# A change to a kernel

A Trainium2 kernel in raw Bass. Each change is traced through the code before it is run; then its result is given, and at the end why.

## The inputs

The reference program's inputs, by name, type and shape:

~~~text
x: float32 [100000, 32]
src: int32 [25000]
dst: int32 [25000]
edge_attr_10: float32 [25000, 10]
edge_attr_3: float32 [25000, 3]
edge_weight: float32 [25000]
L0_gnn_W1: float32 [10, 16]
L0_gnn_W2: float32 [16, 896]
L1_gnn_Wq: float32 [4, 32, 32]
L1_gnn_Wk: float32 [4, 32, 32]
L1_gnn_Wv: float32 [4, 32, 32]
L1_gnn_Wout: float32 [32, 32]
~~~

## The kernel

This version passes the check below. Parts that the changes do not touch are left out, as marked.

~~~python
import numpy as np
import concourse.bass as bass
from concourse import mybir
from contextlib import ExitStack
F32 = mybir.dt.float32
I32 = mybir.dt.int32
BF16 = mybir.dt.bfloat16
F16 = mybir.dt.float16
ALU = mybir.AluOpType
ACT = mybir.ActivationFunctionType
AX = mybir.AxisListType.X
P = 128
FEAT = 32
EMB = 10
HID = 16
MOUT = 8
HEADS = 4
EPS = 1e-5
TANH_GAIN = 1.593
ROW_GAIN = 4096.0
W2_TOP = 16384.0
PW_S = 0.17677669529663687
PW_V = 0.25
BIG = float(1 << 20)
FAR = 1.0e30
STEP_FAR = 200.0
def build_gnn(nc, x, src, dst, attr10, attr3, weight, W1, W2, Wq, Wk, Wv, Wout, out):
    N = x.shape[0]
    E = src.shape[0]
    GA = 7
    T = -(-E // P)
    T = -(-T // (4 * GA)) * (4 * GA)
    TAIL = E - (P - 1) * T
    NG = T // GA
    SC = 4 * MOUT
    VU = 2 * MOUT
    OG = 3 * MOUT
    OUTS = 2 * OG
    ROW = FEAT + MOUT
    NR = 2 * GA
    SLOTS = 3
    UNITS = 5
    KU = 2 * SLOTS * VU
    TURNS = 3
    BY_ACT = (2, 5)
    BY_DVE = tuple(t for t in range(GA) if t not in BY_ACT)
    NDV = len(BY_DVE)
    NACT = len(BY_ACT)
    FIRST = 3
    CH = 7
    NCH = TURNS * GA // CH
    DP = 124
    RPP = N // DP
    DR = -(-RPP // NG)
    ND = NG
    DLAST = RPP - (ND - 1) * DR
    DREM = N - DP * RPP
    assert 0 < TAIL <= T and NG % 2 == 0 and GA % 2 == 1 and NCH % 2 == 1 and T % GA == 0 and 0 < DLAST < DR and DREM <= DP and HEADS == 4
    assert N <= 4 * 25600 and TURNS * GA == CH * NCH and TURNS * 2 == UNITS + 1
    HALF = T // 2
    CT = 14
    NCHUNK = T // CT
    PAIRS = CT // 2
    assert NCHUNK * CT == T and CT % 2 == 0 and HALF <= P and 2 * T <= 512
    NONE_ROW = P * T
    rs = nc.dram_tensor("run_sums", [P * T + P, FEAT], F32, kind="Internal").ap()
    src_cols = nc.dram_tensor("src_by_columns", [T, P], F32, kind="Internal").ap()
    NP = NG // 2
    SLICE1 = {g: d for d, g in enumerate(range(-1, NG - 4, 2))}
    GAP = (len(SLICE1), len(SLICE1) + 1)
    NB = 4
    BW = NB * GA
    NBLK = NG // NB
    S1 = NG // CT
    C1 = S1 + 5
    STEPS = NCHUNK - C1
    D2 = len(SLICE1) + 2
    PER = -(-(ND - D2) // NBLK)
    DRAIN = 3
    assert NBLK * NB == NG and STEPS == NBLK and S1 * CT == NG and PER == 2
    def slices_of(j):
        return range(D2 + j * PER, min(D2 + (j + 1) * PER, ND))
    MARKS = (0, 10, 18, NG - 2, NG)
    SPREADS = (1, CT + 1)
    assert len(SPREADS) == S1
    LEAD1 = 4
    AHEAD = 23
    HF = HEADS * FEAT
    F1 = FEAT + 1
    ctx = ExitStack()
    with ctx:
        def sb(name, shape, dt=F32):
            return ctx.enter_context(nc.sbuf_tensor(name, shape, dt))
        def pb(name, cols=512):
            return ctx.enter_context(nc.psum_tensor(name, [P, cols], F32))
        def sem(name):
            return ctx.enter_context(nc.semaphore(name))
        def part(area, at, *dims, parts=P):
            n = int(np.prod(dims))
            v = area[0:parts, at:at + n]
            names = "abcd"[:len(dims)]
            return v.rearrange(f"p ({' '.join(names)}) -> p {' '.join(names)}", **dict(zip(names, dims))) \
                if len(dims) > 1 else v
# ... lines 104 to 137 left out
        n = TURNS * GA * P // 2
        assert n <= 2 * HEADS * F1 * (GA + 1)
        stackT = [part(agg, at, n, parts=KU).bitcast(F16).rearrange("c (u e) -> c u e", e=P),
                  part(turned_area, 0, n, parts=KU).bitcast(F16).rearrange("c (u e) -> c u e", e=P)]
# ... lines 142 to 151 left out
        at += 2 * FIRST * (HID // 2) * OG
        assert at <= T * FEAT
        hflat = hrow.rearrange("p t u c -> p (t u) c")
        assert ROW * 2 == UNITS * VU
        prod = part(h1d_area, 0, 2 * GA, HID, OG)
        at = 2 * GA * HID * OG
# ... lines 158 to 160 left out
        at += 2 * FEAT * (GA + 1)
        assert at <= T * FEAT
        sameT = sb("sameT", [P, 2, FEAT, GA + 1])
        vmix = sb("vmix", [P, GA, MOUT, 3])
# ... lines 165 to 180 left out
        at += (GA + 1) * HEADS * F1
        assert at <= 16 * T
        at = 0
        decay = part(run_flat, at, 2, HEADS * F1, GA + 1)
# ... lines 185 to 214 left out
        at += 2 * HEADS * FEAT
        assert at <= T * FEAT
        numer = part(turned_area, 0, 2, HEADS * F1, GA + 1)
        late = sb("steps_and_stats", [P, CT * P // 2 + 4 * T])
# ... lines 219 to 292 left out
        at += 2 * P
        assert at <= T * FEAT
        at = 0
        w2s = part(h1d_area, at, HID, OG, parts=SC)
# ... lines 297 to 310 left out
        at += FEAT
        assert at <= 2 * GA * HID * OG
        small = pb("small")
        turn = [pb("turnA"), pb("turnB")]
        tens = [pb("tens0", 1024), pb("tens1", 1024)]
        sums = pb("sums")
# ... lines 317 to 320 left out
        early_parts = small[:, P + GA * HID + T:P + GA * HID + T + S1 * CT]
        assert P + GA * HID + T + S1 * CT <= 512
        is_last_p = part(small, 0, T)
        holds_p = part(small, T, T)
        at = 2 * T
        dsum_p = part(small, at, DR, parts=DP)
        at += DR
        drec_p = part(small, at, DR, parts=DP)
# ... lines 329 to 389 left out
        s_half = sem("first_tiles_halved")
# ... lines 391 to 393 left out
        s_vmix = sem("outputs_read_by_vector")
        s_tanh = sem("gates_ready")
# ... lines 396 to 453 left out
        def pieces_of(n):
            return ((0, 112), (112, n))
        def edge_loads(eng, dest, source, s):
            w = 1 if len(source.shape) == 1 else source.shape[1]
            flat = source if w == 1 else source.rearrange("e c -> (e c)")
            for a, b in pieces_of(P - 1):
                v = flat[a * T * w:b * T * w].rearrange("(p n) -> p n", p=b - a)
                eng.dma_start(dest[a:b, 0:T * w], v).then_inc(s, 16)
            v = flat[(P - 1) * T * w:E * w].rearrange("(p n) -> p n", p=1)
            eng.dma_start(dest[P - 1:P, 0:TAIL * w], v).then_inc(s, 16)
        def cols(ap, g, n=GA):
            return ap[:, g * n:(g + 1) * n]
        def past(g, n):
            return g > n
        def fits(g):
            return g < NG
        def spread(ap, axis, dims):
            full = [slice(None)] * (len(ap.shape) + 1)
            full[axis] = None
            return ap[tuple(full)].to_broadcast(dims)
        def tile_read(g, t):
            if t in BY_ACT:
                return None, g * NACT + (BY_ACT.index(t) + 1)
            return g * NDV + (BY_DVE.index(t) + 1), None
        N_LOADS = 2 * 3 + 2 + GA + 3 + 1
        N_STACKS = 4 * SLOTS
        rs_rows = rs[0:P * T, :].rearrange("(p t) f -> p t f", p=P)
        @block.sync
        def _(sp):
# ... lines 483 to 500 left out
            def rows_of(d):
                return DLAST if d == ND - 1 else DR
            def slice_of(rows, d, n):
                return rows[:, d * (DR * FEAT):(d * DR + n) * FEAT]
            def load(d):
                n = rows_of(d)
                if d > 1:
                    sp.wait_ge(s_dout[d % 2], d // 2 * 16)
                sp.dma_start(xin[0:DP, d % 2, 0:n, :].rearrange("p r f -> p (r f)"), slice_of(xrows, d, n)
                             ).then_inc(s_xl[d % 2], 16)
                if n == DLAST:
                    sp.dma_start(xin[0:DREM, d % 2, DLAST, :], x[DP * RPP:N, :]).then_inc(s_xl[d % 2], 16)
            def store(d):
                n = rows_of(d)
                sp.wait_ge(s_ddone, d + 1)
                sp.dma_start(slice_of(orows, d, n), xin[0:DP, d % 2, 0:n, :].rearrange("p r f -> p (r f)")
                             ).then_inc(s_dout[d % 2], 16)
                if n == DLAST:
                    sp.dma_start(out[DP * RPP:N, :], xin[0:DREM, d % 2, DLAST, :]).then_inc(s_dout[d % 2], 16)
            def store_runs(i):
                a, b = MARKS[i] * GA, MARKS[i + 1] * GA
                sp.wait_ge(s_runc, MARKS[i + 1])
                sp.dma_start(rs_rows[:, a:b], run[:, a:b]).then_inc(s_rs, 16)
# ... lines 524 to 532 left out
            def spread_src(c):
                rows = src_flat[:, c * (CT * P):(c + 1) * (CT * P)]
                sp.dma_start(vb[:, :], rows.to_broadcast([P, CT * P])).then_inc(s_vb, 16)
            spread_src(0)
            sp.wait_ge(s_w2p, 1)
            for place, which in enumerate((0, 1, 0)):
                for u in range(2):
                    rows = slice((u * SLOTS + place) * VU, (u * SLOTS + place + 1) * VU)
                    sp.dma_start(w_s[rows, :, :], w2s_part[u * VU:(u + 1) * VU, which]).then_inc(s_w2, 16)
                    sp.dma_start(w_v[rows, :, u * MOUT:(u + 1) * MOUT], w2v_part[:, which]).then_inc(s_w2, 16)
            for g in range(-1, NG):
                if g in SLICE1:
                    store(SLICE1[g])
                    load(SLICE1[g] + 2)
                if g in SPREADS:
                    c = SPREADS.index(g) + 1
# ... lines 549 to 552 left out
            store_runs(len(MARKS) - 2)
            for c in range(S1 + 1, C1 + 1):
                sp.wait_ge(s_S, c)
                spread_src(c)
# ... lines 557 to 564 left out
            load(GAP[1] + 2)
            for j in range(NBLK):
                if C1 + j + 1 < NCHUNK:
                    sp.wait_ge(s_S, C1 + j + 1)
                    spread_src(C1 + j + 1)
                for d in slices_of(j):
                    store(d)
                    if d + 2 < ND:
# ... lines 573 to 576 left out
        def _(pool):
# ... lines 578 to 606 left out
            for t in range(T):
                g = t // GA
                if t % GA == 0 and g >= LEAD1:
                    pool.wait_ge(s_cen, g - LEAD1 + 1)
                paced(t)
                for side, idx in enumerate((idx_s, idx_d)):
                    nc.gpsimd.indirect_dma_start(
                        xs[:, t, side, :], None, x, bass.IndirectOffsetOnAxis(ap=idx[:, t:t + 1], axis=0)
# ... lines 615 to 632 left out
            def scatter(g):
                pool.wait_ge(s_orow, g + 1)
                for t in range(g * GA, (g + 1) * GA):
                    nc.gpsimd.indirect_dma_start(
                        out, bass.IndirectOffsetOnAxis(ap=sidx[:, t:t + 1], axis=0), aggr[:, t, :], None,
                        bounds_check=N - 1, oob_is_err=False
                    ).then_inc(s_osc, 16)
# ... lines 640 to 650 left out
        def _(act):
            act.wait_ge(s_wz, 1)
            loads = []
            def load(dest, source):
                act.dma_start(dest, source).then_inc(s_wl, 16)
                loads.append(1)
            w2_rows = W2.rearrange("j (i u w) -> i u j w", i=7, w=MOUT)
            WA_S, WB_S, WA_G, WB_G, WC, WD, WE = range(7)
            load(w2d, w2_rows[WD])
            load(w2e, w2_rows[WE])
            for rows, plan in ((slice(0, VU), (WA_S, WA_G, WC)), (slice(VU, SC), (WB_S, WB_G, WE))):
                for col, which in enumerate(plan):
                    load(w2s[rows, :, col * MOUT:(col + 1) * MOUT], w2_rows[which])
            for t in range(GA):
                load(w1bd[t * EMB:(t + 1) * EMB, t * HID:(t + 1) * HID], W1)
            for a, w in enumerate((Wq, Wk, Wv)):
                load(wqk[:, a, :], w.rearrange("h f o -> (h f) o"))
            load(wout, Wout)
            assert len(loads) == N_LOADS
            act.wait_ge(s_vsq, 1)
            nc.scalar.activation(length, length2, ACT.Sqrt).then_inc(s_vstd, 1)
# ... lines 672 to 684 left out
            def square(n):
                act.wait_ge(s_cen, n + 1)
                nc.scalar.activation(sqr, cen, ACT.Square).then_inc(s_sq, 1)
                nc.scalar.activation(cen, cen, ACT.Relu).then_inc(s_pos, 1)
            def deviation(n):
                act.wait_ge(s_var, n + 1)
                nc.scalar.activation(stat[:, 2, :], stat[:, 1, :], ACT.Sqrt, bias=eps_row[:, 0:1],
                                     scale=1.0 / (FEAT * ROW_GAIN ** 2)).then_inc(s_std, 1)
            def dense_square(d):
                act.wait_ge(s_dcen, d + 1)
                nc.scalar.activation(dsqr[0:DP], dcen[0:DP], ACT.Square).then_inc(s_dsq, 1)
            def dense_deviation(d):
                act.wait_ge(s_dvar, d + 1)
                nc.scalar.activation(dstat[0:DP, 2, :], dstat[0:DP, 1, :], ACT.Sqrt, bias=eps[0:DP, 0:1],
                                     scale=1.0 / FEAT).then_inc(s_dstd, 1)
            def stage_emb(n):
                nc.scalar.copy(embB[:], cols(emb, n)).then_inc(s_embB, 1)
            def take_emb(n):
                act.wait_ge(s_embT, n + 1)
                nc.scalar.copy(embT[:], small[0:GA * EMB, 0:P]).then_inc(s_embS, 1)
            def hidden(n, b):
                act.wait_ge(s_hps, n + 1)
                if past(n, 1):
                    act.wait_ge(s_tfree, (n - 1) * NDV)
                nc.scalar.activation(hid[:, b].rearrange("p t j -> p (t j)"), small[:, P:P + GA * HID], ACT.Relu,
                                     scale=hid_gain[:, 0:1]).then_inc(s_hid, 1)
            def first_parts(n):
                act.wait_ge(s_h, n + 1)
                nc.scalar.copy(slots[:, :, 0:2, :], spread(hflat, 2, [P, UNITS * GA, 2, VU])).then_inc(s_hi, 1)
            def turned(n, b, chunks):
                for c in chunks:
                    act.wait_ge(s_turn, n * NCH + (c + 1))
                    nc.scalar.copy(stackT[b][:, c * CH:(c + 1) * CH, :].rearrange("c u e -> c (u e)"),
                                   turn[(b + c) % 2][0:KU, :].bitcast(F16)[:, 0:CH * P]).then_inc(s_turned, 1)
            def multiply(g, b, t):
                act.wait_ge(s_tens, g * GA + (t + 1))
                if past(g, 0):
                    if t < FIRST:
                        act.wait_ge(s_half, g)
                    else:
                        act.wait_ge(s_sumB, g)
                bank = tens[(b + t) % 2][:, :].rearrange("p (a c) -> p a c", a=2)
                for j in range(HID):
                    last = nc.scalar.activation(prod[:, 2 * t:2 * t + 2, j, :], bank[:, :, j * OG:(j + 1) * OG],
                                                ACT.Copy, scale=hid[:, b, t, j:j + 1])
                last.then_inc(s_tact, 1)
            def flags(g, b):
                if past(g, 1):
                    act.wait_ge(s_run, g - 1)
                nc.scalar.copy(sameT[:, b, :, 1:], cols(same, g)[:, None, :].to_broadcast([P, FEAT, GA])
                               ).then_inc(s_same, 1)
            def gates(g):
                act.wait_ge(s_vmix, g + 1)
                nc.scalar.activation(gate[:, 0], outs[:, :, 0:VU], ACT.Tanh).then_inc(s_tanh, 1)
            def count_early(t):
                act.wait_ge(s_diff1, t + 1)
                nc.scalar.activation(below[:, t % 4], early_in, ACT.Sigmoid, bias=bias_q[:, t:t + 1], scale=256.0,
                                     accum_out=greater[:, t:t + 1]).then_inc(s_cnt1, 1)
            def keep_run(g, b):
                act.wait_ge(s_run, g + 1)
                nc.scalar.copy(cols(run, g), runT[:, b, :, 1:].rearrange("p f t -> p t f")).then_inc(s_runc, 1)
# ... lines 746 to 754 left out
            turned(0, 0, range(2))
            dense_square(0)
            square(1)
            turned(0, 0, range(2, NCH))
            deviation(1)
            dense_deviation(0)
            def group(k, b):
                g = k * 2 + b
                next1, next2 = fits(g + 1), fits(g + 2)
                if next1:
                    take_emb(g + 1)
                if next2:
                    stage_emb(g + 2)
                multiply(g, b, BY_ACT[0])
                if next1:
                    first_parts(g + 1)
                if next2:
                    square(g + 2)
                if g in SLICE1:
                    dense_square(SLICE1[g])
                if past(g, 0):
                    gates(g - 1)
                if next1:
                    hidden(g + 1, 1 - b)
                    turned(g + 1, 1 - b, range(1))
                multiply(g, b, BY_ACT[1])
                if next1:
                    turned(g + 1, 1 - b, range(1, 2))
                if next2:
                    deviation(g + 2)
                if g in SLICE1:
                    dense_deviation(SLICE1[g])
                if past(g, 0):
                    keep_run(g - 1, 1 - b)
                flags(g, b)
                if next1:
                    turned(g + 1, 1 - b, range(2, NCH))
                count_early(g)
            group(0, 0)
            act.wait_ge(s_free0, 1)
            act.wait_ge(s_srcD, 32)
            act.wait_ge(s_gbd, 16 * 8)
            group(0, 1)
            for k in range(1, NP - 1):
                group(k, 0)
                group(k, 1)
            group(NP - 1, 0)
            group(NP - 1, 1)
            gates(NG - 1)
            keep_run(NG - 1, 1)
            def compare(c, pairs):
                of = cols(bias_q, c, CT)
                to = cols(greater, c, CT)
                for i in pairs:
                    act.wait_ge(s_diff, (c - S1) * PAIRS + (i + 1))
                    bank = found_in[i % 2]
                    for j in range(2):
                        t = 2 * i + j
                        last = nc.scalar.activation(below[:, t % 4], bank[:, j * T:(j + 1) * T], ACT.Sigmoid,
                                                    bias=of[:, t:t + 1], scale=256.0, accum_out=to[:, t:t + 1])
                    last.then_inc(s_cnt, 1)
            for c in range(S1, C1):
                compare(c, range(PAIRS))
                if c - S1 < len(GAP):
                    dense_square(GAP[c - S1])
                    dense_deviation(GAP[c - S1])
            def dst_square(j):
                act.wait_ge(s_dc, j + 1)
                nc.scalar.activation(cols(run, j, BW), cols(h1d, j, BW), ACT.Square)
                nc.scalar.activation(cols(h1d, j, BW), cols(h1d, j, BW), ACT.Relu).then_inc(s_dq, 1)
            def dst_deviation(j):
                act.wait_ge(s_dv, j + 1)
                nc.scalar.activation(cols(stat_d[:, 2, :], j, BW), cols(stat_d[:, 2, :], j, BW), ACT.Sqrt,
                                     bias=eps[:, 0:1], scale=1.0 / FEAT).then_inc(s_dd, 1)
            for j in range(NBLK):
                first, *more = slices_of(j)
                dense_square(first)
                dst_square(j)
                dense_deviation(first)
                dst_deviation(j)
                compare(C1 + j, range(4))
                for d in more:
                    dense_square(d)
                    dense_deviation(d)
                compare(C1 + j, range(4, PAIRS))
            def src_square(g, b):
                act.wait_ge(s_bc, g + 1)
                if past(g, 1):
                    act.wait_ge(s_bv, g - 1)
                nc.scalar.activation(q1s[:, b], c1s[:, b], ACT.Square)
                nc.scalar.activation(cols(aggr, g), c1s[:, b], ACT.Relu).then_inc(s_bq, 1)
            def src_deviation(g):
                act.wait_ge(s_bv, g + 1)
                nc.scalar.activation(cols(stat_d[:, 3, :], g), cols(stat_d[:, 3, :], g), ACT.Sqrt, bias=eps[:, 0:1],
                                     scale=1.0 / FEAT).then_inc(s_bd, 1)
            def take_turned(g, b):
                act.wait_ge(s_hdT, g + 1)
                if past(g, 1):
                    act.wait_ge(s_y, g - 1)
                nc.scalar.copy(rowsT[:, b, 0, :], turn[0][:, 0:2 * P])
                nc.scalar.copy(rowsT[0:3 * FEAT, b, 1, :], turn[0][0:3 * FEAT, 2 * P:4 * P]).then_inc(s_hdS, 1)
            def segment_steps(g, b):
                nc.scalar.copy(far_run[:, b, :, 1:], cols(same_far, g)[:, None, :].to_broadcast([P, HEADS, GA])
                               ).then_inc(s_far, 1)
            def exponentials(g, b):
                act.wait_ge(s_sm, g + 1)
                nc.scalar.activation(share[:, b, :, 1:], below_max, ACT.Exp)
                nc.scalar.activation(decay[:, b, HF:, 1:], max_step, ACT.Exp)
                nc.scalar.activation(decay[:, b, 0:HF, 1:].rearrange("p (h f) t -> p h f t", h=HEADS),
                                     spread(max_step, 2, [P, HEADS, FEAT, GA]), ACT.Exp)
                nc.scalar.copy(cols(max_all.rearrange("p h t -> p t h"), g),
                               max_run[:, b, :, 1:].rearrange("p h t -> p t h")).then_inc(s_e, 1)
            def first_segments(g, b):
                act.wait_ge(s_num, g + 1)
                for t in range(GA):
                    last = nc.scalar.activation(
                        head_rows[:, t, :], numer[:, b, :, 1 + t], ACT.Copy,
                        scale=last_of_first[:, g * GA + t:g * GA + t + 1])
                last.then_inc(s_hb, 1)
            def take_out(g):
                act.wait_ge(s_osum, g + 1)
                nc.scalar.copy(cols(aggr, g).rearrange("p t f -> p (t f)"), out_rows).then_inc(s_orow, 1)
                if fits(g + 1):
                    nc.scalar.copy(head_rows[:, GA, :], head_sum).then_inc(s_hkeep, 1)
# ... lines 879 to 905 left out
        def _(pe):
# ... lines 907 to 936 left out
            def turn_emb(n):
                pe.wait_ge(s_embB, n + 1)
                if past(n, 0):
                    pe.wait_ge(s_embS, n)
                if past(n, 1):
                    pe.wait_ge(s_cnt1, n - 1)
                nc.tensor.transpose(small[0:GA * EMB, 0:P], embB[:].rearrange("p t c -> p (t c)"), ident[:]
                                    ).then_inc(s_embT, 1)
            def hidden_product(n):
                pe.wait_ge(s_embS, n + 1)
                if past(n, 0):
                    pe.wait_ge(s_hid, n)
                nc.tensor.matmul(small[:, P:P + GA * HID], embT[:], w1bd[:], start=True, stop=True).then_inc(s_hps, 1)
            def turn_units(n, b, chunks):
                pe.wait_ge(s_lo, n + 1)
                for c in chunks:
                    if past(n, 0) or c > 1:
                        pe.wait_ge(s_turned, n * NCH + (c - 1))
                    bank = turn[(b + c) % 2][0:KU, :].bitcast(F16)
                    for i in range(CH):
                        t, u = divmod(c * CH + i, TURNS)
                        at = (t * UNITS + 2 * u) * SLOTS * VU
                        mm = nc.tensor.transpose(bank[:, i * P:(i + 1) * P], stack[:, at:at + KU], identh[:])
                    mm.then_inc(s_turn, 1)
            def product(g, b, t):
                pe.wait_ge(s_turned, g * NCH + ((TURNS * t + TURNS - 1) // CH + 1))
                if past(g, 0) or t > 1:
                    by_vector, by_scalar = tile_read(g, t - 2) if t > 1 else tile_read(g - 1, t - 2 + GA)
                    if by_vector is None:
                        pe.wait_ge(s_tact, by_scalar)
                    else:
                        pe.wait_ge(s_tfree, by_vector)
                bank = tens[(b + t) % 2]
                nc.tensor.matmul(bank[:, 0:HID * OG], stackT[b][:, TURNS * t, :], w_s[:].rearrange("c j o -> c (j o)"),
                                 start=True, stop=True)
                vec = bank[:, 512:512 + HID * OG].rearrange("p (j o) -> p j o", o=OG)
                nc.tensor.matmul(vec[:, :, 0:2 * MOUT], stackT[b][:, TURNS * t + 1, :], w_v[:], start=True, stop=True)
                nc.tensor.matmul(vec[:, :, 2 * MOUT:], stackT[b][0:KU // 2, TURNS * t + 2, :],
                                 w_v[0:KU // 2, :, 0:MOUT], start=True, stop=True).then_inc(s_tens, 1)
            def sum_tiles(terms, n, a, b):
                for j in range(n):
                    mm = nc.tensor.matmul(sums[:, a * OUTS:b * OUTS].rearrange("p (c o) -> p c o", o=OG), ident[:],
                                          terms[:, :, j, :], start=(j == 0), stop=(j == n - 1))
                return mm
            def sum_rest(g):
                pe.wait_ge(s_tfree, (g + 1) * NDV)
                pe.wait_ge(s_tact, (g + 1) * NACT)
                if past(g, 0):
                    pe.wait_ge(s_tanh, g)
                    pe.wait_ge(s_vmix, g)
                n = HID
                if g >= NG - DRAIN:
                    pe.wait_ge(s_rest, g - (NG - DRAIN) + 1)
                    n = HID // 2
                sum_tiles(prod[:, 2 * FIRST:], n, FIRST, GA).then_inc(s_sumB, 1)
            def sum_first(g):
                pe.wait_ge(s_half, g + 1)
                sum_tiles(first_half, HID // 2, 0, FIRST).then_inc(s_sumA, 1)
            def search_early(t):
                pe.wait_ge(s_S, t // CT + 1)
                pe.wait_ge(s_hid, min(t + 2, NG))
                of = steps[:, t % CT * P:(t % CT + 1) * P]
                nc.tensor.matmul(early_parts[:, t:t + 1], of, one_col[:], start=True, stop=True)
                nc.tensor.matmul(early_in, of, dhi[:], start=True, stop=False)
                nc.tensor.matmul(early_in, of, dlo[:], start=False, stop=True).then_inc(s_diff1, 1)
            def group(k, b):
                g = k * 2 + b
                more = fits(g + 1)
                product(g, b, 0)
                product(g, b, 1)
                if more:
                    turn_emb(g + 1)
                product(g, b, 2)
                if past(g, 0):
                    sum_rest(g - 1)
                product(g, b, 3)
                if past(g, 0):
                    sum_first(g - 1)
                product(g, b, 4)
                if more:
                    hidden_product(g + 1)
                    turn_units(g + 1, 1 - b, range(1))
                product(g, b, 5)
                if more:
                    turn_units(g + 1, 1 - b, range(1, 2))
                product(g, b, 6)
                if more:
                    turn_units(g + 1, 1 - b, range(2, NCH))
                search_early(g)
            turn_emb(0)
            hidden_product(0)
            turn_units(0, 0, range(NCH))
            group(0, 0)
            group(0, 1)
            for k in range(1, NP - 1):
                group(k, 0)
                group(k, 1)
            group(NP - 1, 0)
            group(NP - 1, 1)
            sum_rest(NG - 1)
            sum_first(NG - 1)
            def search(c, pairs):
                pe.wait_ge(s_S, c + 1)
                for i in pairs:
                    if i == 0 and past(c, S1):
                        pe.wait_ge(s_cnt, (c - S1) * PAIRS)
                    elif i > 1 or past(c, S1):
                        pe.wait_ge(s_cnt, (c - S1) * PAIRS + (i - 1))
                    bank = found_in[i % 2]
                    for j in range(2):
                        tile = 2 * i + j
                        of = steps[:, tile * P:(tile + 1) * P]
                        nc.tensor.matmul(parts_at[i % 2][:, i // 2, j:j + 1], of, one_col[:], start=True, stop=True)
                        nc.tensor.matmul(bank[:, j * T:(j + 1) * T], of, dhi[:], start=True, stop=False)
                        mm = nc.tensor.matmul(bank[:, j * T:(j + 1) * T], of, dlo[:], start=False, stop=True)
                    mm.then_inc(s_diff, 1)
            def cross(n, done):
                pe.wait_ge(s_ends, done + 1)
                if done == 0:
                    pe.wait_ge(s_firsts, 16)
                nc.tensor.transpose(small[0:n, 0:P], ends[:, 0, 0:n], ident[:])
                nc.tensor.transpose(small[0:n, P:2 * P], ends[:, 1, 0:n], ident[:]).then_inc(s_endT, 1)
                pe.wait_ge(s_carT, done + 1)
                nc.tensor.transpose(small[:, 2 * P:2 * P + n], carryT[0:n, 0, :], ident[0:n, 0:n])
                nc.tensor.transpose(small[:, 2 * P + FEAT:2 * P + FEAT + n], carryT[0:n, 1, :],
                                    ident[0:n, 0:n]).then_inc(s_car, 1)
            pe.wait_ge(s_tanh, NG)
            pe.wait_ge(s_vmix, NG)
            cross(FEAT, 0)
            search(S1, range(PAIRS))
            for c in range(S1 + 1, NCHUNK):
                search(c, range(PAIRS))
            def turn_rows(g):
                pe.wait_ge(s_bq, g + 1)
                if past(g, 0):
                    pe.wait_ge(s_hdS, g)
                for side, rows in enumerate((cols(h1d, g), cols(aggr, g))):
                    rows = rows.rearrange("p t f -> p (t f)")
                    nc.tensor.transpose(turn[0][:, side * P:(side + 1) * P], rows[:, 0:P], ident[:])
                    mm = nc.tensor.transpose(turn[0][0:3 * FEAT, (2 + side) * P:(3 + side) * P], rows[:, P:], ident[:])
                mm.then_inc(s_hdT, 1)
            def of_heads(bank, b, side, w):
                at = slice(side * P, (side + 1) * P)
                nc.tensor.matmul(bank[:, 0:4 * P], rowsT[:, b, 0, at],
                                 w[:, :, :].rearrange("p t e -> p (t e)"), start=True, stop=True)
                return nc.tensor.matmul(bank[:, 4 * P:GA * P], rowsT[0:3 * FEAT, b, 1, at],
                                        w[0:3 * FEAT, 0:3, :].rearrange("p t e -> p (t e)"), start=True, stop=True)
            def query(g, b):
                pe.wait_ge(s_hdS, g + 1)
                if past(g, 0):
                    pe.wait_ge(s_qfree, g)
                of_heads(tens[0], b, 0, gbd).then_inc(s_q, 1)
            def outputs(g, b):
                if past(g, 0):
                    pe.wait_ge(s_num, g)
                for n in (slice(0, HF // 2), slice(HF // 2, HF)):
                    nc.tensor.matmul(terms[:, n, 1:5].rearrange("p n t -> p t n"), rowsT[:, b, 0, P:],
                                     ubd[:, :, n], start=True, stop=True)
                    mm = nc.tensor.matmul(terms[:, n, 5:].rearrange("p n t -> p t n"), rowsT[0:3 * FEAT, b, 1, P:],
                                          ubd[0:3 * FEAT, 0:3, n], start=True, stop=True)
                mm.then_inc(s_y, 1)
# ... lines 1098 to 1111 left out
            def group2(g, b):
                if fits(g + 1):
                    turn_rows(g + 1)
                    query(g + 1, 1 - b)
                outputs(g, b)
                if past(g, 0):
                    sum_heads(g - 1)
            pe.wait_ge(s_gbd, 16 * 8)
            pe.wait_ge(s_hs, NBLK)
            turn_rows(0)
            query(0, 0)
# ... lines 1123 to 1130 left out
        def _(dve):
# ... lines 1132 to 1255 left out
            def row_sums(k, b):
                n = k * 2 + b
                dve.wait_ge(s_gath[n % LEAD1], (n // LEAD1 + 1) * (16 * NR))
                v.tensor_reduce(stat[:, 0, :], cols(xs, n).rearrange("p t s f -> p (t s) f"), AX, ALU.add)
            def centre(n):
                v.scalar_tensor_tensor(cen, cols(xs, n).rearrange("p t s f -> p (t s) f"), float(FEAT),
                                       spread(stat[:, 0, :], 2, [P, NR, FEAT]), ALU.mult, ALU.subtract
                                       ).then_inc(s_cen, 1)
            def variance(n):
                dve.wait_ge(s_sq, n + 1)
                v.tensor_reduce(stat[:, 1, :], sqr, AX, ALU.add).then_inc(s_var, 1)
# ... lines 1267 to 1284 left out
            def second_part(n):
                dve.wait_ge(s_hi, n + 1)
                v.tensor_tensor(slots[:, :, 2, :], hflat, slots[:, :, 0, :], ALU.subtract).then_inc(s_lo, 1)
            def halve(g):
                v.drain()
                if past(g, 0):
                    dve.wait_ge(s_sumA, g)
                dve.wait_ge(s_tact, g * NACT + 1)
                v.tensor_tensor(first_half, prod[:, 0:2 * FIRST, 0:HID // 2, :],
                                prod[:, 0:2 * FIRST, HID // 2:, :], ALU.add).then_inc(s_half, 1)
            def halve_rest(g):
                v.drain()
                dve.wait_ge(s_tact, (g + 1) * NACT)
                rest = prod[:, 2 * FIRST:]
                v.tensor_tensor(rest[:, :, 0:HID // 2, :], rest[:, :, 0:HID // 2, :], rest[:, :, HID // 2:, :], ALU.add
                                ).then_inc(s_rest, 1)
            def multiply(g, b, t):
                dve.wait_ge(s_tens, g * GA + (t + 1))
                if t == 0:
                    dve.wait_ge(s_hid, g + 1)
                v.tensor_tensor(
                    prod[:, 2 * t:2 * t + 2],
                    tens[(b + t) % 2][:, :].rearrange("p (a c) -> p a c", a=2)[:, :, 0:HID * OG].rearrange(
                        "p a (j o) -> p a j o", o=OG),
                    hid[:, b, t, :][:, None, :, None].to_broadcast([P, 2, HID, OG]), ALU.mult).then_inc(s_tfree, 1)
            def dense_sums(d, dsum=dstat[0:DP, 0, :]):
                pieces = 1 if d == ND - 1 else 0
                dve.wait_ge(s_xl[d % 2], (d // 2 + 1 + pieces) * 16)
                v.tensor_reduce(dsum, xin[0:DP, d % 2], AX, ALU.add)
            def dense_centre(d, dsum=dstat[0:DP, 0, :]):
                v.scalar_tensor_tensor(dcen[0:DP], xin[0:DP, d % 2], float(FEAT),
                                       spread(dsum, 2, [DP, DR, FEAT]),
                                       ALU.mult, ALU.subtract).then_inc(s_dcen, 1)
            def dense_variance(d):
                dve.wait_ge(s_dsq, d + 1)
                v.tensor_reduce(dstat[0:DP, 1, :], dsqr[0:DP], AX, ALU.add).then_inc(s_dvar, 1)
            def dense_scale(d, drec=dstat[0:DP, 3, :]):
                dve.wait_ge(s_dstd, d + 1)
                v.reciprocal(drec, dstat[0:DP, 2, :])
                v.drain()
                v.scalar_tensor_tensor(dcen[0:DP], dcen[0:DP], 0.0, spread(drec, 2, [DP, DR, FEAT]),
                                       ALU.max, ALU.mult)
            def dense_add(d):
                v.drain()
                v.tensor_tensor(xin[0:DP, d % 2], xin[0:DP, d % 2], dcen[0:DP], ALU.add).then_inc(s_ddone, 1)
# ... lines 1330 to 1353 left out
            second_part(0)
            dense_sums(0)
            v.drain()
            dense_centre(0)
            row_sums(0, 1)
            v.drain()
            centre(1)
            variance(1)
            dense_variance(0)
            def outputs(g, b):
                dve.wait_ge(s_sumB, g + 1)
                dve.wait_ge(s_sumA, g + 1)
                v.tensor_tensor(vmix[:], spread(outs[:, :, VU:OG], 3, [P, GA, MOUT, 3]),
                                spread(cols(unit, g), 2, [P, GA, MOUT, 3]), ALU.mult)
                v.tensor_copy(msgT[:, :, 0:1], runT[:, 1 - b, :, GA:])
                v.drain()
                v.tensor_tensor(vmix[:], vmix[:], outs[:, :, OG:].rearrange("p t (k w) -> p t w k", k=3), ALU.add
                                ).then_inc(s_vmix, 1)
            def messages(g, b):
                dve.wait_ge(s_tanh, g + 1)
                v.tensor_tensor(gate[:, 1], gate[:, 0], spread(cols(wn, g), 2, [P, GA, VU]), ALU.mult)
                v.drain()
# ... lines 1376 to 1385 left out
            def search_steps(c):
                dve.wait_ge(s_vb, (c + 1) * 16)
                if past(c, S1):
                    dve.wait_ge(s_diff, (c - S1) * PAIRS)
                elif past(c, 0):
                    dve.wait_ge(s_diff1, c * CT)
                v.tensor_scalar(steps[:], vb[:], first_dst[:, 0:1], None, ALU.is_ge).then_inc(s_S, 1)
            dve.wait_ge(s_w2, 16 * N_STACKS)
            dve.wait_ge(s_zeroD, 16)
            def group(k, b):
                g = k * 2 + b
                next1, next2 = fits(g + 1), fits(g + 2)
                multiply(g, b, 0)
                multiply(g, b, 1)
                if g % CT == 0:
                    search_steps(g // CT)
                if past(g, NG - DRAIN):
                    halve_rest(g - 1)
                if next1:
                    normalize(g + 1)
                if next2:
                    row_sums(k + 1, b)
                if g - 1 in SLICE1:
                    dense_scale(SLICE1[g - 1])
                    dense_add(SLICE1[g - 1])
                else:
                    v.drain()
                if next2:
                    centre(g + 2)
                if g in SLICE1:
                    dense_sums(SLICE1[g])
                if past(g, 0):
                    dve.wait_ge(s_sumB, g)
                multiply(g, b, 3)
                if next1:
                    second_part(g + 1)
                if g in SLICE1:
                    v.drain()
                    dense_centre(SLICE1[g])
                if past(g, 0):
                    outputs(g - 1, 1 - b)
                multiply(g, b, 4)
                halve(g)
                if past(g, 0):
                    messages(g - 1, 1 - b)
                else:
                    v.drain()
                if next2:
                    variance(g + 2)
                if g in SLICE1:
                    dense_variance(SLICE1[g])
                multiply(g, b, 6)
            group(0, 0)
# ... lines 1439 to 1448 left out
            def take_early():
                dve.wait_ge(s_cnt1, S1 * CT)
                v.tensor_copy(found_i[:], greater[:, 0:S1 * CT])
                v.tensor_copy(found_pad[:, 1], early_parts)
# ... lines 1453 to 1466 left out
            def decode(c):
                dve.wait_ge(s_cnt, (c - S1 + 1) * PAIRS)
                above = cols(greater, c, CT)
                v.tensor_copy(found_i[:, 0:CT], above)
                v.drain()
                v.tensor_copy(found_f[:, 0], found_i[:, 0:CT])
                v.drain()
                v.tensor_tensor(found_f[:, 1], above, found_f[:, 0], ALU.subtract)
                v.drain()
                by_pair = found_pad[:, 0, 0:16].rearrange("p (m i j) -> p m i j", i=2, j=2)
                for i in range(2):
                    at = by_pair[:, 0:(PAIRS + 1 - i) // 2, i, :]
                    v.scalar_tensor_tensor(at, parts_at[i][:, 0:(PAIRS + 1 - i) // 2, :], float(T), at, ALU.mult,
                                           ALU.subtract)
                v.drain()
                v.tensor_scalar(found_f[:, 1], found_f[:, 1], 0.00124, None, ALU.is_gt)
                v.drain()
                v.scalar_tensor_tensor(found_f[:, 0], found_f[:, 0], no_row[:, 1:2], found_f[:, 1], ALU.add, ALU.mult)
                v.drain()
                v.tensor_scalar(cols(ridx, c, CT), found_f[:, 0], no_row[:, 0:1], None, ALU.add).then_inc(s_ridx, 1)
            def cross(n, done, far):
                v.drain().then_inc(s_ends, 1)
                if done == 0:
                    decode_early()
                    dense_sums(GAP[0])
                    v.drain()
                    dense_centre(GAP[0])
                dve.wait_ge(s_endT, done + 1)
                if far:
# ... lines 1496 to 1524 left out
            v.tensor_scalar(same_far[:], same[:], FAR, -FAR, ALU.mult, ALU.add)
            dense_variance(GAP[0])
            dense_scale(GAP[0], drec_p)
            dense_add(GAP[0])
            dense_sums(GAP[1], dsum_p)
            v.drain()
            dense_centre(GAP[1], dsum_p)
            dense_variance(GAP[1])
            dve.wait_ge(s_back, 16)
            v.tensor_tensor(run[:, :, :], run[:, :, :], spread(is_last_p, 2, [P, T, FEAT]), ALU.mult)
# ... lines 1535 to 1541 left out
            v.drain()
            assert C1 == S1 + 5
            x1d = xs[:, :, 1, :]
            dense_scale(GAP[1], drec_p)
            dense_add(GAP[1])
            def dst_centre(j):
                at = cols(x1d, j, BW)
                v.tensor_tensor(at, at, cols(run, j, BW), ALU.add)
                v.drain()
                v.tensor_reduce(dst_sum, at, AX, ALU.add)
                v.drain()
                v.scalar_tensor_tensor(cols(h1d, j, BW), at, float(FEAT),
                                       spread(dst_sum, 2, [P, BW, FEAT]),
                                       ALU.mult, ALU.subtract).then_inc(s_dc, 1)
            def dst_variance(j):
                dve.wait_ge(s_dq, j + 1)
                v.tensor_reduce(cols(stat_d[:, 2, :], j, BW), cols(run, j, BW), AX, ALU.add).then_inc(s_dv, 1)
            def dst_scale(j):
                dve.wait_ge(s_dd, j + 1)
                v.reciprocal(dst_rec, cols(stat_d[:, 2, :], j, BW))
                v.drain()
                v.tensor_tensor(cols(h1d, j, BW), cols(h1d, j, BW), spread(dst_rec, 2, [P, BW, FEAT]), ALU.mult
                                ).then_inc(s_hs, 1)
            decode(C1 - 1)
            v.tensor_tensor(last_of_first[:], is_last[:], first_run[:], ALU.mult)
            v.tensor_scalar(step_far[:], same[:, 0:T], STEP_FAR, -STEP_FAR, ALU.mult, ALU.add)
            for j in range(NBLK):
                first, *more = slices_of(j)
                dense_sums(first, dsum_p)
                v.drain()
                dense_centre(first, dsum_p)
                dst_centre(j)
                if past(j, 0):
                    dst_scale(j - 1)
                    decode(C1 + j - 1)
                search_steps(C1 + j)
                dense_variance(first)
                dst_variance(j)
                dense_scale(first, drec_p)
                dense_add(first)
                for d in more:
                    dense_sums(d, dsum_p)
                    v.drain()
                    dense_centre(d, dsum_p)
                    dense_variance(d)
                    dense_scale(d, drec_p)
                    dense_add(d)
            decode(NCHUNK - 1)
            dst_scale(NBLK - 1)
            src_scale = stat_d[:, 3, :]
            def source_rows(g, b):
                dve.wait_ge(s_rsg[g], 16 * GA)
                v.tensor_tensor(cols(aggr, g), cols(aggr, g), cols(xs, g)[:, :, 0, :], ALU.add)
                v.drain()
                v.tensor_reduce(src_sum, cols(aggr, g), AX, ALU.add)
                v.drain()
                v.scalar_tensor_tensor(c1s[:, b], cols(aggr, g), float(FEAT),
                                       spread(src_sum, 2, [P, GA, FEAT]), ALU.mult,
                                       ALU.subtract).then_inc(s_bc, 1)
            def source_variance(g, b):
                dve.wait_ge(s_bq, g + 1)
                v.tensor_reduce(cols(stat_d[:, 3, :], g), q1s[:, b], AX, ALU.add).then_inc(s_bv, 1)
            def weigh(g, b):
                dve.wait_ge(s_e, g + 1)
                v.tensor_tensor(weights, share[:, b, :, 1:], spread(cols(src_scale, g), 1, [P, HEADS, GA]), ALU.mult)
                v.tensor_copy(share[:, b, :, 0:1], numer[:, 1 - b, HF:, GA:])
            def weighted(g, b):
                dve.wait_ge(s_y, g + 1)
                at = terms[:, :, 1:].rearrange("p (h f) t -> p h f t", h=HEADS)
                v.tensor_tensor(at, at, spread(weights, 2, [P, HEADS, FEAT, GA]), ALU.mult)
                v.tensor_copy(terms[:, :, 0:1], numer[:, 1 - b, 0:HF, GA:])
            def accumulate(g, b):
                if past(g, 1):
                    dve.wait_ge(s_hb, g - 1)
                v.tensor_tensor_scan(numer[:, b, HF:].rearrange("p n t -> p (n t)"),
                                     decay[:, b, HF:].rearrange("p n t -> p (n t)"),
                                     share[:, b].rearrange("p h t -> p (h t)"), 0.0, ALU.mult, ALU.add)
                v.tensor_tensor_scan(numer[:, b, 0:HF].rearrange("p n t -> p (n t)"),
                                     decay[:, b, 0:HF].rearrange("p n t -> p (n t)"),
                                     terms.rearrange("p n t -> p (n t)"), 0.0, ALU.mult, ALU.add).then_inc(s_num, 1)
            def divide(g, b):
                if past(g, 0):
                    dve.wait_ge(s_osum, g)
                v.tensor_tensor(heads_out, numer[:, b, 0:HF, 1:].rearrange("p (h f) t -> p h t f", h=HEADS),
                                spread(den_rec, 3, [P, HEADS, GA, FEAT]), ALU.mult).then_inc(s_val, 1)
            def group2(g, b):
# ... lines 1628 to 1663 left out
                if fits(g + 2):
                    source_rows(g + 2, b)
            dve.wait_ge(s_dv, NBLK)
            v.memset(decay, 0.0)
            v.memset(numer, 0.0)
# ... lines 1669 to 1725 left out
_INS = ['x', 'src', 'dst', 'edge_attr_10', 'edge_attr_3', 'edge_weight', 'L0_gnn_W1', 'L0_gnn_W2',
        'L1_gnn_Wq', 'L1_gnn_Wk', 'L1_gnn_Wv', 'L1_gnn_Wout']
def kernel(**inputs):
# ... lines 1729 to 1734 left out
    for name in _INS:
        a = _np.ascontiguousarray(inputs[name])
        arrays[f"in_{name}"] = a
        args.append(nc.dram_tensor(f"in_{name}", a.shape, _mybir.dt.from_np(a.dtype), kind="ExternalInput").ap())
    shape = arrays["in_x"].shape
    args.append(nc.dram_tensor("out_dram", shape, _mybir.dt.float32, kind="ExternalOutput").ap())
# ... lines 1741 to 1743 left out
~~~

## The check

Each version is built for the chip and then run in the instruction-level simulator with its race detector on. The run must end, and the outputs must be finite and agree with the reference within bounds. A version can fail by a data race, a semaphore race, a deadlock, NaN or inf, wrong values, a read of memory that it has not written, or a refusal by the build. The simulator fills memory that was never written with NaN and refuses most reads of bytes that still belong to an earlier tile.

## Change 1, to the kernel above

~~~diff
--- before.py
+++ after.py
@@ -66,7 +66,7 @@
     rs = nc.dram_tensor("run_sums", [P * T + P, FEAT], F32, kind="Internal").ap()
     src_cols = nc.dram_tensor("src_by_columns", [T, P], F32, kind="Internal").ap()
     NP = NG // 2
-    SLICE1 = {g: d for d, g in enumerate(range(-1, NG - 4, 2))}
+    SLICE1 = {g: d for d, g in enumerate(g for g in range(-1, NG - 4) if g % 4 != 3 or g < 0)}
     GAP = (len(SLICE1), len(SLICE1) + 1)
     NB = 4
     BW = NB * GA
@@ -77,7 +77,7 @@
     D2 = len(SLICE1) + 2
     PER = -(-(ND - D2) // NBLK)
     DRAIN = 3
-    assert NBLK * NB == NG and STEPS == NBLK and S1 * CT == NG and PER == 2
+    assert NBLK * NB == NG and STEPS == NBLK and S1 * CT == NG and PER == 1
     def slices_of(j):
         return range(D2 + j * PER, min(D2 + (j + 1) * PER, ND))
     MARKS = (0, 10, 18, NG - 2, NG)
@@ -780,6 +780,7 @@
                 multiply(g, b, BY_ACT[1])
                 if next1:
                     turned(g + 1, 1 - b, range(1, 2))
+                count_early(g)
                 if next2:
                     deviation(g + 2)
                 if g in SLICE1:
@@ -789,7 +790,6 @@
                 flags(g, b)
                 if next1:
                     turned(g + 1, 1 - b, range(2, NCH))
-                count_early(g)
             group(0, 0)
             act.wait_ge(s_free0, 1)
             act.wait_ge(s_srcD, 32)
@@ -827,16 +827,13 @@
                 nc.scalar.activation(cols(stat_d[:, 2, :], j, BW), cols(stat_d[:, 2, :], j, BW), ACT.Sqrt,
                                      bias=eps[:, 0:1], scale=1.0 / FEAT).then_inc(s_dd, 1)
             for j in range(NBLK):
-                first, *more = slices_of(j)
-                dense_square(first)
+                for d in slices_of(j):
+                    dense_square(d)
                 dst_square(j)
-                dense_deviation(first)
+                for d in slices_of(j):
+                    dense_deviation(d)
                 dst_deviation(j)
-                compare(C1 + j, range(4))
-                for d in more:
-                    dense_square(d)
-                    dense_deviation(d)
-                compare(C1 + j, range(4, PAIRS))
+                compare(C1 + j, range(PAIRS))
             def src_square(g, b):
                 act.wait_ge(s_bc, g + 1)
                 if past(g, 1):
@@ -991,6 +988,9 @@
                 sum_tiles(prod[:, 2 * FIRST:], n, FIRST, GA).then_inc(s_sumB, 1)
             def sum_first(g):
                 pe.wait_ge(s_half, g + 1)
+                if past(g, 0):
+                    pe.wait_ge(s_tanh, g)
+                    pe.wait_ge(s_vmix, g)
                 sum_tiles(first_half, HID // 2, 0, FIRST).then_inc(s_sumA, 1)
             def search_early(t):
                 pe.wait_ge(s_S, t // CT + 1)
@@ -1017,12 +1017,12 @@
                     hidden_product(g + 1)
                     turn_units(g + 1, 1 - b, range(1))
                 product(g, b, 5)
+                search_early(g)
                 if more:
                     turn_units(g + 1, 1 - b, range(1, 2))
                 product(g, b, 6)
                 if more:
                     turn_units(g + 1, 1 - b, range(2, NCH))
-                search_early(g)
             turn_emb(0)
             hidden_product(0)
             turn_units(0, 0, range(NCH))
@@ -1033,8 +1033,8 @@
                 group(k, 1)
             group(NP - 1, 0)
             group(NP - 1, 1)
+            sum_first(NG - 1)
             sum_rest(NG - 1)
-            sum_first(NG - 1)
             def search(c, pairs):
                 pe.wait_ge(s_S, c + 1)
                 for i in pairs:
@@ -1566,24 +1566,19 @@
             v.tensor_tensor(last_of_first[:], is_last[:], first_run[:], ALU.mult)
             v.tensor_scalar(step_far[:], same[:, 0:T], STEP_FAR, -STEP_FAR, ALU.mult, ALU.add)
             for j in range(NBLK):
-                first, *more = slices_of(j)
-                dense_sums(first, dsum_p)
-                v.drain()
-                dense_centre(first, dsum_p)
+                for d in slices_of(j):
+                    dense_sums(d, dsum_p)
+                    v.drain()
+                    dense_centre(d, dsum_p)
                 dst_centre(j)
                 if past(j, 0):
                     dst_scale(j - 1)
                     decode(C1 + j - 1)
                 search_steps(C1 + j)
-                dense_variance(first)
+                for d in slices_of(j):
+                    dense_variance(d)
                 dst_variance(j)
-                dense_scale(first, drec_p)
-                dense_add(first)
-                for d in more:
-                    dense_sums(d, dsum_p)
-                    v.drain()
-                    dense_centre(d, dsum_p)
-                    dense_variance(d)
+                for d in slices_of(j):
                     dense_scale(d, drec_p)
                     dense_add(d)
             decode(NCHUNK - 1)
~~~

### Trace

1. The diff in order.
 - `SLICE1`: more groups carry a dense slice. This touches `xin`, `dcen`, `dsqr`, `dstat`, `s_xl`, `s_dout`, `s_dcen`, `s_dsq`, `s_dvar`, `s_dstd`, `s_ddone`.
 - The assert becomes `PER == 1`.
 - ACT `count_early(g)` moves ahead of `deviation(g + 2)` (`s_diff1`, `s_cnt1`, bank `small`).
 - The ACT block loop runs over all slices, with one undivided `compare`.
 - `sum_first` gains waits on `s_tanh` and `s_vmix` (bank `sums`).
 - PE `search_early(g)` moves to just after product 5.
 - The final `sum_first` and `sum_rest` swap.
 - The DVE block loop is regrouped.

2. Constants. `len(SPREADS) == S1` gives S1 = 2, so NG = 28, T = 196, NCHUNK = 14, C1 = 7 and NBLK = 7. ND = 28. The new `SLICE1` keys are -1, 0, 1, 2, 4, 5, 6, 8, 9, 10, 12, 13, 14, 16, 17, 18, 20, 21, 22, numbered 0 to 18. `GAP` = (19, 20), D2 = 21 and PER = ceil(7/7) = 1, so the assert holds. `slices_of(j)` is the single slice 21 + j, and the last is 27. Every slice is covered once. The unpacking of `first` disappears along with its uses.

3. Does `xin` arrive in time when slices are adjacent? SP at key g runs `store(d)`, which waits `s_ddone >= d + 1`, then `load(d + 2)`, which waits `s_dout[d % 2] >= (d + 2)//2*16`.
 - First trips: slice 0 is finished by `dense_add(0)` in group 0. Slice 1 is summed in group 0, and its load must precede the loop, since loop loads start at 2. `search_steps(0)` precedes `dense_sums(1)` in group 0 and needs `spread_src(0)`, printed before the SP loop, so anything SP issued ahead of it cannot wait on later DVE work. The text of the initial loads is left out.
 - Slice 2 is summed in group 1. `load(2)` follows `store(0)`, released in group 0.
 - Middle: slice 9 at g = 10 needs `load(9)`, issued after `store(7)` at key 8, released in group 9.
 - Last: slice 18 at g = 22 needs `load(18)`, after `store(16)` at key 20, released in group 21.
 
 Each chain points backwards. The count also matches: before load d, d//2 stores of that parity exist, so `s_dout` has one meaning at each wait. The exact places of the `store_runs` calls inside the loop are left out.

4. Do adjacent slices overwrite `dcen`, `dsqr` or `dstat`? DVE group g runs `dense_scale(d-1)`, `dense_add(d-1)`, later `dense_sums(d)`, `v.drain()`, `dense_centre(d)`. `dense_centre(d)` overwrites `dcen`. ACT's read of the old `dcen` ended before `s_dsq` reached d, which `dense_variance(d-1)` awaited. ACT's `dense_square(d)` rewrites `dsqr` only after `s_dcen >= d + 1`, and the variance that read `dsqr` precedes that on DVE with a drain between. `dense_deviation(d)` writes `dstat[2]` after `s_dvar >= d + 1`, later on DVE than the reciprocal of d-1. The single set of buffers suffices.

5. Does the missing `v.drain()` in the else branch expose `centre(g + 2)` to stale `stat[:, 0]`? The Trainium skill warns that the pipeline flush does not make a same-engine read-after-write safe. Where `g - 1 in SLICE1`, `dense_add` itself begins with `v.drain()` and `dense_scale` stands in between, so the row sums have landed.

6. Can adjacent slices deadlock the engines? In group g, ACT's `dense_square(d)` waits for `dense_centre(d)`, which follows `second_part(g + 1)`. That needs `s_hi` from `first_parts(g + 1)`, earlier on ACT. `dense_deviation(d)` waits for `dense_variance(d)`, after `messages(g - 1)`, whose `s_tanh >= g` comes from `gates(g - 1)`, earlier on ACT. `dense_scale(d)` runs in group g + 1, after ACT's group g. No ring forms.

7. `search_early` moved: is `small` free? It waits `s_hid >= min(g + 2, 28)`, so `hidden(g + 1)` has read its part; that also implies `take_emb(g + 1)` ended. The next PE write is `turn_emb(g + 2)`, which waits `s_cnt1 >= g + 1`, so `count_early(g)` has finished reading. For g = 0, `turn_emb(1)` has no count wait but precedes `search_early(0)`. For g = 27 the wait is 28, already reached. The definition of `early_in` is left out, but its reader and writer remain paired by `s_diff1` and `s_cnt1`.

8. Does `count_early` in its new place stall? ACT has just done tile 5 and `turned(g + 1, ..., range(1, 2))`. PE issues `search_early(g)` before chunk 1, so it was issued before that `s_turn` value. Its `s_S` wait is met by `search_steps`, near the start of DVE group 0 or 14. `search_steps(1)` waits `s_diff1 >= 14`, ending with `search_early(13)`, in group 13. PE's wait for `s_hid` is served before tile 5 on ACT. The order is consistent.

9. The `sums` bank. In the loop `sum_rest(g-1)` still precedes `sum_first(g-1)` and already holds the same waits. At the end `sum_first(27)` goes first; without new waits it would write while `gates(26)` or `outputs(26)` reads. The added lines wait `s_tanh >= 27` and `s_vmix >= 27`, both produced in group 27, so the bank is idle. Its `s_half >= 28` comes from `halve(27)`, whose `s_sumA >= 27` precedes. Do the two groups spoil each other by `start=True`? The Trainium skill says this clears bits, not data, over the bank; the first group is complete by then, so its values remain. `outputs` waits both semaphores, so order is indifferent to it.

10. The block loop, j = 0, 3, 6 (slices 21, 24, 27). DVE order: sums, drain, centre, `dst_centre`, earlier `dst_scale`, earlier decode, `search_steps`, variance, `dst_variance`, scale, add. ACT order: dense square, `dst_square`, dense deviation, `dst_deviation`, compare. `search_steps(C1 + j)` waits for searches released by the previous block's `compare`, so ACT's wait on `s_dvar` ends. `decode(C1 + j - 1)` likewise uses the previous compare. `load(D2 + j + 1)` is issued after `store(D2 + j - 1)`: for slice 27 that is block 5's predecessor, so it arrives. Slice 27 has parity 1 and waits (13 + 1 + 1)*16 = 240; loads 1, 3, ..., 27 give 14, plus the extra piece, 15*16 = 240. Agreement.

11. Weighing. No printed line yields an unordered access, an unmet wait or a missed slice. The riskiest new access is the early final `sum_first` into `sums`, closed by `pe.wait_ge(s_tanh, g)` and `pe.wait_ge(s_vmix, g)`. Remaining doubt sits in left-out SP and prologue lines. The forecast is a pass.

Verdict before the run: it passes the check (chance of passing: 85 in 100).

### Result

The version passed the check. It also gave the right result on a Trainium2 chip.

## Why change 1 passed

A near version failed with a data race:

~~~text
PsumBankConflict: PSUM bank conflict (core 0): PE WRITE(sums) and the earlier Activation READ(sums) both use PSUM bank 7, partitions 0-31, and nothing orders them: the earlier instruction is Activation instruction #1337 and engine PE is only synchronized with Activation instructions through #1336.
Prior Instruction I-4728 : ACT Activation wait:S[outputs_read_by_vector]>=27 out=[dt.float32@gate_set:[[224, 128], [1, 112]]] in=[dt.float32@sums_set:[[512, 128], [48, 7], [1, 16]], 0, 1, 0] func=ActivationFunctionType.Tanh  update:S[gates_ready]++1
[cut]
~~~

From that version to this one:

~~~diff
--- before.py
+++ after.py
@@ -989,4 +989,7 @@
             def sum_first(g):
                 pe.wait_ge(s_half, g + 1)
+                if past(g, 0):
+                    pe.wait_ge(s_tanh, g)
+                    pe.wait_ge(s_vmix, g)
                 sum_tiles(first_half, HID // 2, 0, FIRST).then_inc(s_sumA, 1)
             def search_early(t):
~~~

The easiest place to break was the tail, where `sum_first(NG - 1)` now runs before `sum_rest(NG - 1)`. In the earlier kernel `sum_rest(27)` came first, and its `pe.wait_ge(s_tanh, g)` covered both writes to `sums`. Here `sum_first` carries its own wait.

The near version lacks exactly these lines. Its message names PE writing `sums` against the ACT Tanh that waits `outputs_read_by_vector>=27`, which is `gates(26)`. The old wait `s_half >= 28` does not cover it. `halve(27)` needs only `s_tact >= 27*2 + 1 = 55`, from `multiply(27, b, 2)`, and ACT issues `gates(26)` directly after that. This fits the message: PE is synchronized through #1336, and the Tanh is #1337.

`s_tanh >= 27` closes the pair. By the code, the added `s_vmix` wait is redundant at this place: `outputs(26)` precedes `halve(27)` on DVE, which drains first.

The deciding rule is in the Trainium skill's PSUM page, and the message agrees: TensorE and ScalarE must not access one bank and quadrant at the same time.

The trace in hindsight. Step 9 decided it and named the right lines. Its clause that without the new waits PE could write while `outputs(26)` reads is false: `halve(27)` drains after `outputs(26)` on DVE before it raises `s_half` to 28, so only `gates(26)` was exposed.

Step 5 is false in "the missing `v.drain()` in the else branch": that branch holds the drain, and the other branch lacks it. The drain inside `dense_add` still closes the case.

Step 7 is false in "The next PE write is `turn_emb(g + 2)`" for g = 26 and 27, since no group 28 exists. So `search_early(27)` has no `s_cnt1` wait against `count_early(26)`. Product 4 of group 27 closes it by waiting `s_tact >= 55`, which follows `count_early(26)` on ACT.

Step 3 rested on left-out initial loads, and step 7 on the unprinted `early_in`. The pass settles those doubts for this run.

To carry over. When two PE writers of one PSUM bank and quadrant are swapped, check that the waits PE has passed by the new first writer cover every earlier reader of that bank and quadrant. Recheck the last trip, where a wait carried by a next-group call does not exist.
